# Cross-attention block with layer norms, residuals and a butterfly-factor MLP

A Trainium2 kernel in raw Bass, and a series of changes to it. Each change is traced through the code, then its result is given.

The kernel runs eight batches of 112 queries against 375 keys, in a loop of two trips of three steps followed by two more steps. The sync engine moves context, stacked query and key parts and row maxima by DMA into three-slot buffers; the tensor engine projects, scores and multiplies by V; the scalar engine copies and exponentiates; the vector engine takes maxima, clamps scores and normalizes; the Pool engine expands the MLP weights. PSUM is divided by bank: two for maxima, a ring of three for scores, one for the attention output and two for projections. All order between engines is written by hand as semaphore increments, most of them on finished instructions, and counted waits. After the batches, seven token tiles pass through the output projection, the second layer norm, the Gelu layer and the contraction.

## The inputs

The reference program's inputs, by name, type and shape:

~~~text
x: float32 [8, 112, 256]
ctx_768: float32 [8, 375, 192]
L0_xattn_Wq: float32 [256, 256]
L0_xattn_bq: float32 [256]
L0_xattn_Wk: float32 [192, 256]
L0_xattn_bk: float32 [256]
L0_xattn_Wv: float32 [192, 256]
L0_xattn_bv: float32 [256]
L0_xattn_Wo: float32 [256, 256]
L0_xattn_bo: float32 [256]
L0_ffn_W_exp: float32 [256, 1024]
L0_ffn_b_exp: float32 [1024]
L0_ffn_up_weights: float32 [10, 512, 2, 2]
L0_ffn_up_bias: float32 [1024]
L0_ffn_down_weights: float32 [10, 512, 2, 2]
L0_ffn_W_con: float32 [1024, 256]
L0_ffn_b_con: float32 [256]
L0_ffn_down_bias: float32 [256]
~~~

## The kernel

This version passes the check below. Parts that the changes do not touch are left out, as marked.

~~~python
from contextlib import ExitStack
import concourse.bass as bass
from concourse import mybir
F32 = mybir.dt.float32
BF16 = mybir.dt.bfloat16
I32 = mybir.dt.int32
ALU = mybir.AluOpType
ACT = mybir.ActivationFunctionType
AX = mybir.AxisListType
P = 128
NB, NQ, NKV = 8, 112, 375
C, CKV, H, D = 256, 192, 16, 16
NT = NB * NQ
TILES = NT // P
KC = CKV // 2
KEYS = [(0, 128), (128, 128), (256, 119)]
KP = 384
GH, NG = 4, H // 4
SLOTS, SROW = 6, 6 * D
VW = D + 1
QW = NQ + 1
HID, J = 1024, 8
LOW, HIGH = 7, 3
TW = sum(J * 2 ** (s + 1) for s in range(LOW))
CLAMP = 10000.0
BOUNDED = 9500.0
BOUNDED_BITS = 0x46147000
EPS = 1e-5
MISC = 5
K_PART = [0, 0, 0, 1, 1, 2]
Q_PART = [0, 1, 2, 0, 1, 0]
HALVES = [(0, 4), (4, 3)]
FULL = 6
def program(nc, x, ctx, wq, bq, wk, wv, wo, bo, wexp, fu, fd, cu, cd, upb, wcon, bcon, dbias,
            ident, identb, out):
    es = ExitStack()
    with es:
        def sb(name, shape, dt=F32):
            return es.enter_context(nc.sbuf_tensor(name, shape, dt))
        def sem(name):
            return es.enter_context(nc.semaphore(name))
        psum = es.enter_context(nc.psum_tensor("psum", [P, 8, 512], F32))
        MAXB, RINGB, OB, JB = [0, 1], [2, 3, 4], 5, [6, 7]
# ... lines 44 to 79 left out
        probs = sb("probs", [P, 6, GH, QW])
        o_t, linv = sb("o_t", [P, NG * 4, 32]), sb("linv", [P, NG * 4])
        o_back = sb("o_back", [P, NG, P])
        o_n, mean_v, lsum = sb("o_n", [P, NG, NT]), sb("mean_v", [P, NG, NB]), sb("lsum", [P, NB])
        ltot, isnan, ones = sb("ltot", [P, 1]), sb("isnan", [P, 1]), sb("ones", [P, 1])
        nans = sb("nans", [1, 1])
        bsum = sb("bsum", [P, C])
        nm_dram = nc.dram_tensor("nm_dram", [NB, 2, 8, NQ], BF16).ap()
        S = {n: sem(n) for n in """
            x_in ctx_in0 ctx_in1 ctx_in2 wq_in wk_in wv_in ident_in up_in wexp_in cu_in down_in wcon_in misc_in
            dve_set ln_stats ln_rstd ln_done xt_ready ring_free q_ready qh_done q32_done qr_done qm_done ql_done
            qst_in0 qst_in1 qst_in2 kst_in0 kst_in1 kst_in2 row_in0 row_in1 rep_out rep_in0 rep_in1
            low_up low_dn u_ready u_in up_high down_high pool_step
            k_ready kh_done k_done km_done kl_done v_ready v_done
            dve_passed sp_passed s_ready s_done nm_done nt_ready nt_done dve_step flag_set
            st_ready bounded p_free o_taken o_step sums_taken
            nan_step nan_ready nan_in patched
            ring_ready base_done base2_done o2_ready x1_done st2 rstd2 pool2 xn2_done t2_ready t2_done
            h_ready y_ready y_done y_out
        """.split()}
        ctx_in = [S["ctx_in0"], S["ctx_in1"], S["ctx_in2"]]
        qst_in = [S["qst_in0"], S["qst_in1"], S["qst_in2"]]
        kst_in = [S["kst_in0"], S["kst_in1"], S["kst_in2"]]
        rep_in = [S["rep_in0"], S["rep_in1"]]
        RING0 = 16
        def ring_bank(n):
            return RINGB[n % 3]
        def score_bank(c):
            return ring_bank(RING0 + c)
        def block_of_scores(c):
            return psum[:, score_bank(c), 0:GH * NQ].rearrange("p (h t) -> p h t", h=GH)
        def full(i, u):
            return not isinstance(i, int) or 3 * i + u < FULL
        def steps(engine, step):
            with engine.Fori(0, 2, 1) as i:
                for u in range(3):
                    step(i, u)
            for u in range(2):
                step(2, u)
        block = es.enter_context(nc.Block())
        @block.sync
        def _(sp):
            def load_ctx(b, slot):
                sp.dma_start(ctx_sb[slot][:, :, :], ctx[b]).then_inc(ctx_in[slot], 16)
            def stack_q(b, slot):
                for s in range(SLOTS):
                    sp.dma_start(qst[s * D:(s + 1) * D, slot, :, :],
                                 q_part[Q_PART[s]][:, :, bass.ds(b * NQ, NQ)]).then_inc(qst_in[slot], 16)
            def stack_k(b, slot, parts):
                for s in range(SLOTS):
                    if K_PART[s] in parts:
                        sp.dma_start(kst[s * D:(s + 1) * D, slot, :, 0:NKV],
                                     k_part[K_PART[s]][:, :, :]).then_inc(kst_in[slot], 16)
            def row_of_maxima(b, slot, half):
                sp.dma_start(qst[SROW:SROW + 1, slot, 8 * half:8 * half + 8, :], nmT[half][:, :])\
                    .then_inc(S[f"row_in{half}"], 16)
            def store_maxima(b, half):
                sp.dma_start(nm_dram[b, half], nmT[half][:, :]).then_inc(S["rep_out"], 16)
            def spread_maxima(b, half, turn, first=False):
                if not first:
                    sp.wait_ge(rep_in[1 - half], 16 * (b + half))
                    sp.sem_inc(S["sp_passed"], 1)
                sp.wait_ge(S["rep_out"], 16 * (turn + 1))
                sp.sem_inc(S["sp_passed"], 1)
                src = nm_dram[b, half].rearrange("h t -> (h t)").partition_broadcast(P)
                sp.dma_start(rep[half][:, :, :].rearrange("p h t -> p (h t)"), src).then_inc(rep_in[half], 16)
            sp.dma_start(x_sb[:, :, :], x).then_inc(S["x_in"], 16)
            load_ctx(0, 0)
            sp.dma_start(wv_sb[:, :, :], wv).then_inc(S["wv_in"], 16)
            load_ctx(1, 1)
            sp.dma_start(wcon_sb[:, :, :], wcon).then_inc(S["wcon_in"], 16)
            sp.dma_start(bo_sb[:, :], bo.partition_broadcast(P)).then_inc(S["misc_in"], 16)
            sp.dma_start(bcon_sb[:, :], bcon.partition_broadcast(P)).then_inc(S["misc_in"], 16)
            sp.dma_start(db_sb[:, :], dbias.partition_broadcast(P)).then_inc(S["misc_in"], 16)
            sp.dma_start(upb_sb[:, :], upb).then_inc(S["misc_in"], 16)
            sp.dma_start(wo_sb[:, :, :], wo).then_inc(S["misc_in"], 16)
            sp.wait_ge(S["low_up"], LOW - 1)
            sp.dma_start(table[:, 0:TW], fd).then_inc(S["down_in"], 16)
            sp.wait_ge(S["dve_set"], 1)
            sp.wait_ge(S["kl_done"], 2)
            stack_k(0, 0, (0, 1, 2))
            sp.wait_ge(S["ql_done"], 2)
            stack_q(0, 0)
            sp.wait_ge(S["kl_done"], 4)
            stack_k(1, 1, (0, 1, 2))
            stack_q(1, 1)
            sp.wait_ge(S["ql_done"], 4)
            sp.wait_ge(S["nt_done"], 1)
            row_of_maxima(0, 0, 0)
            store_maxima(0, 0)
            spread_maxima(0, 0, 0, first=True)
            def step(i, u):
                b = 3 * i + u
                s0, s1, s2 = u, (u + 1) % 3, (u + 2) % 3
                if full(i, u):
                    sp.wait_ge(S["v_ready"], 3 * b + 3)
                    sp.sem_inc(S["sp_passed"], 1)
                    load_ctx(b + 2, s2)
                sp.wait_ge(S["nt_done"], 2 * b + 2)
                row_of_maxima(b, s0, 1)
                store_maxima(b, 1)
                if full(i, u):
                    sp.wait_ge(S["st_ready"], 12 * b + 1)
                    sp.sem_inc(S["sp_passed"], 1)
                    stack_q(b + 2, s2)
                    sp.wait_ge(S["kh_done"], 2 * (b + 2) + 2)
                    stack_k(b + 2, s2, (0,))
                sp.wait_ge(S["bounded"], 12 * b + 3)
                sp.sem_inc(S["sp_passed"], 1)
                spread_maxima(b, 1, 2 * b + 1)
                more = full(i, u) or b < NB - 1
                if more:
                    sp.wait_ge(S["nt_done"], 2 * b + 3)
                    row_of_maxima(b + 1, s1, 0)
                    store_maxima(b + 1, 0)
                if full(i, u):
                    sp.wait_ge(S["km_done"], 2 * (b + 2) + 2)
                    stack_k(b + 2, s2, (1,))
                    sp.wait_ge(S["kl_done"], 2 * (b + 2) + 2)
                    stack_k(b + 2, s2, (2,))
                if more:
                    sp.wait_ge(S["bounded"], 12 * b + 6)
                    sp.sem_inc(S["sp_passed"], 1)
                    spread_maxima(b + 1, 0, 2 * b + 2)
            steps(sp, step)
            for t in range(TILES):
                sp.wait_ge(S["y_done"], t + 1)
                sp.dma_start(out[:, t, :], x_sb[:, t, :]).then_inc(S["y_out"], 16)
            sp.wait_ge(S["y_out"], 16 * TILES)
        @block.tensor
        def _(pe):
            mm = nc.tensor.matmul
            def project_k(b, slot, mg, bank):
                for kc in range(2):
                    k = KC + kc
                    last = mm(psum[:, bank, 0:NKV], wk_sb[0:k, kc, mg, :], ctx_sb[slot][0:k, kc, :],
                              start=(kc == 0), stop=(kc == 1))
                last.then_inc(S["k_ready"], 1)
            def project_v(b, slot, c, bank):
                first, n = KEYS[c]
                for kc in range(2):
                    k = KC + kc
                    last = mm(psum[0:n, bank, 0:C], ctx_sb[slot][0:k, kc, first:first + n], wv_sb[0:k, kc, :],
                              start=(kc == 0), stop=(kc == 1))
                last.then_inc(S["v_ready"], 1)
            def score_pair(b, slot, p):
                if not (isinstance(b, int) and 8 * b + p == 0):
                    pe.wait_ge(S["s_done"], 8 * b + p)
                for n in range(2):
                    last = mm(psum[0:NQ, MAXB[n], 0:NKV], qst[0:SROW, slot, 2 * p + n, :],
                              kst[0:SROW, slot, 2 * p + n, 0:NKV], start=True, stop=True)
                last.then_inc(S["s_ready"], 1)
            def transpose_maxima(b, half, bank):
                pe.wait_ge(S["nm_done"], 2 * b + half + 1)
                nc.tensor.transpose(psum[0:8, bank, 0:NQ // 2].bitcast(BF16), negmaxb[:, 8 * half:8 * half + 8],
                                    identb_sb[0:NQ, 0:NQ]).then_inc(S["nt_ready"], 1)
            def scores_t(b, slot, g):
                for c in range(3):
                    pe.wait_ge(S["ring_free"], RING0 + 12 * b + 3 * g + c - 2)
                    for j in range(GH):
                        h = GH * g + j
                        last = mm(block_of_scores(c)[:, j, :], kst[0:SROW + 1, slot, h, P * c:P * c + P],
                                  qst[0:SROW + 1, slot, h, :], start=True, stop=True)
                    last.then_inc(S["st_ready"], 1)
            def times_v(b, slot, g):
                if g == 0:
                    pe.wait_ge(S["o_taken"], b + 1)
                for c in range(3):
                    n = KEYS[c][1]
                    pe.wait_ge(S["ring_free"], RING0 + 12 * b + 3 * g + c + 1)
                    for j in range(GH):
                        last = mm(psum[32 * j:32 * j + VW, OB, P * g:P * g + QW],
                                  v_sb[slot][0:n, c, GH * g + j, :], probs[0:n, (3 * g + c) % 6, j, :],
                                  start=(c == 0), stop=(c == 2))
                    last.then_inc(S["p_free"], 1)
            ring = [0]
            def ring_task():
                n = ring[0]
                ring[0] += 1
                if n >= 3:
                    pe.wait_ge(S["ring_free"], n - 2)
                return ring_bank(n)
            pe.wait_ge(S["wk_in"], 16)
            pe.wait_ge(S["ctx_in0"], 16)
            project_k(0, 0, 0, JB[0])
            project_k(0, 0, 1, JB[1])
            pe.wait_ge(S["ident_in"], 32)
            for t0 in range(0, TILES, 2):
                bank = ring_task()
                n = min(2, TILES - t0)
                for t in range(t0, t0 + n):
                    pe.wait_ge(S["ln_done"], t + 1)
                    for kc in range(2):
                        last = nc.tensor.transpose(psum[:, bank, (2 * (t - t0) + kc) * P:(2 * (t - t0) + kc + 1) * P],
                                                   xn[:, t, kc * P:(kc + 1) * P], ident_sb[:, :])
                last.then_inc(S["xt_ready"], 1)
            pe.wait_ge(S["wq_in"], 32)
            for half in range(2):
                for mg in range(2):
                    bank = ring_task()
                    pe.wait_ge(S["ring_free"], 2 if half == 0 else 4)
                    for kc in range(2):
                        last = mm(psum[:, bank, 0:448], wq_sb[:, kc, mg, :], xnT[:, kc, 448 * half:448 * half + 448],
                                  start=(kc == 0), stop=(kc == 1))
                    last.then_inc(S["q_ready"], 1)
            pe.wait_ge(S["wv_in"], 16)
            pe.wait_ge(S["k_done"], 1)
            project_v(0, 0, 0, JB[0])
# ... lines 288 to 318 left out
            def step(i, u):
                b = 3 * i + u
                s0, s1, s2 = u, (u + 1) % 3, (u + 2) % 3
                proj = full(i, u)
                more = proj or b < NB - 1
                turn1 = i + (u + 1) // 3
                turn2 = i + (u + 2) // 3
                for g in range(NG):
                    if more:
                        if g == 0:
                            pe.wait_ge(qst_in[s1], 16 * SLOTS * (turn1 + 1))
                            pe.wait_ge(kst_in[s1], 16 * SLOTS * (turn1 + 1))
                        score_pair(b + 1, s1, 2 * g)
                    if g == 0:
                        pe.wait_ge(S["row_in0"], 16 * (b + 1))
                    if g == 2:
                        pe.wait_ge(S["row_in1"], 16 * (b + 1))
                    scores_t(b, s0, g)
                    if more:
                        score_pair(b + 1, s1, 2 * g + 1)
                    if g == 0:
                        pe.wait_ge(S["v_done"], 3 * (b + 2) if proj else 3 * NB)
                        transpose_maxima(b, 1, JB[0])
                        if proj:
                            pe.wait_ge(ctx_in[s2], 16 * (turn2 + 1))
                            pe.wait_ge(S["v_done"], 3 * (b + 1) + 2)
                            project_k(b + 2, s2, 0, JB[1])
                    if g == 1:
                        if proj:
                            pe.wait_ge(S["nt_done"], 2 * b + 2)
                            project_k(b + 2, s2, 1, JB[0])
                            pe.wait_ge(S["k_done"], 2 * (b + 2) + 1)
                        elif more:
                            pe.wait_ge(S["v_done"], 3 * NB)
                        if more:
                            transpose_maxima(b + 1, 0, JB[1])
                    if g == 2 and proj:
                        pe.wait_ge(S["k_done"], 2 * (b + 2) + 2)
                        project_v(b + 2, s2, 0, JB[0])
                        pe.wait_ge(S["nt_done"], 2 * (b + 1) + 1)
                        project_v(b + 2, s2, 1, JB[1])
                    times_v(b, s0, g)
                if proj:
                    pe.wait_ge(S["v_done"], 3 * (b + 2) + 1)
                    project_v(b + 2, s2, 2, JB[0])
# ... lines 364 to 377 left out
            def project_out(t):
                if t == 0:
                    pe.wait_ge(S["patched"], 1)
                if t >= 2:
                    pe.wait_ge(S["x1_done"], t - 1)
                for g in range(NG):
                    last = mm(psum[:, JB[t % 2], 0:C], o_n[:, g, t * P:(t + 1) * P], wo_sb[:, g, :],
                              start=(g == 0), stop=(g == NG - 1))
                last.then_inc(S["o2_ready"], 1)
            def transpose_ln(t):
                pe.wait_ge(S["xn2_done"], t + 1)
                if t >= 2:
                    pe.wait_ge(S["t2_done"], t - 1)
                for kc in range(2):
                    last = nc.tensor.transpose(psum[:, MAXB[t % 2], kc * P:(kc + 1) * P],
                                               xn[:, t, kc * P:(kc + 1) * P], ident_sb[:, :])
                last.then_inc(S["t2_ready"], 1)
            def hidden(half):
                t0, n = HALVES[half]
                pe.wait_ge(S["t2_done"], t0 + n)
                for j in range(J):
                    bank = ring_task()
                    for kc in range(2):
                        last = mm(psum[:, bank, 0:n * P], wup[:, kc, j * P:(j + 1) * P],
                                  xnT[:, kc, t0 * P:(t0 + n) * P], start=(kc == 0), stop=(kc == 1))
                    last.then_inc(S["h_ready"], 1)
            def contract(half):
                t0, n = HALVES[half]
                pe.wait_ge(S["ring_free"], RING0 + 12 * NB + 8 + J * (half + 1))
                for t in range(t0, t0 + n):
                    if t >= 2:
                        pe.wait_ge(S["y_done"], t - 1)
                    else:
                        pe.wait_ge(S["x1_done"], TILES)
                    for j in range(J):
                        last = mm(psum[:, JB[t % 2], 0:C], hid[:, half, j, (t - t0) * P:(t - t0 + 1) * P],
                                  wdn[:, j, :], start=(j == 0), stop=(j == J - 1))
                    last.then_inc(S["y_ready"], 1)
            for t in range(4):
                project_out(t)
            pe.wait_ge(S["down_high"], 1)
            pe.wait_ge(S["low_dn"], LOW - 1)
            for n in range(4):
                bank = ring_task()
                for m in range(2):
                    j = 2 * n + m
                    last = mm(psum[:, bank, m * C:(m + 1) * C], low[0][:, P * j:P * j + P], wcon_sb[:, j, :],
                              start=True, stop=True)
                last.then_inc(S["ring_ready"], 1)
            for t in range(4):
                transpose_ln(t)
            pe.wait_ge(S["ring_free"], RING0 + 12 * NB + 4)
            hidden(0)
            for t in range(4, TILES):
                project_out(t)
            for t in range(4, TILES):
                transpose_ln(t)
            contract(0)
            hidden(1)
            contract(1)
        @block.scalar
        def _(act):
            af = nc.scalar.activation
            act.dma_start(ident_sb[:, :], ident).then_inc(S["ident_in"], 16)
            act.dma_start(identb_sb[:, :], identb).then_inc(S["ident_in"], 16)
            act.dma_start(wk_sb[:, :, :, :], wk).then_inc(S["wk_in"], 16)
            act.dma_start(wq_sb[:, :, :, :], wq).then_inc(S["wq_in"], 16)
            act.dma_start(bq_sb[:, :], bq).then_inc(S["wq_in"], 16)
            act.dma_start(table[:, 0:TW], fu).then_inc(S["up_in"], 16)
            act.dma_start(wexp_sb[:, :, :], wexp).then_inc(S["wexp_in"], 16)
            act.dma_start(cu_sb[:, :, :, :, :], cu).then_inc(S["cu_in"], 16)
            act.dma_start(cd_sb[:, :, :, :, :], cd).then_inc(S["wcon_in"], 16)
            def k_high(n, mg, bank):
                act.wait_ge(S["k_ready"], n + 1)
                af(k_part[0][:, mg, :], psum[:, bank, 0:NKV], ACT.Copy).then_inc(S["kh_done"], 1)
            def k_mid(n, mg):
                act.wait_ge(S["k_done"], n + 1)
                af(k_part[1][:, mg, :], k_rest[:, mg, :], ACT.Copy).then_inc(S["km_done"], 1)
            def copy_v(n, slot, c, bank):
                act.wait_ge(S["v_ready"], n + 1)
                m = KEYS[c][1]
                af(v_sb[slot][0:m, c, :, 0:D], psum[0:m, bank, 0:C].rearrange("p (h d) -> p h d", h=H),
                   ACT.Copy).then_inc(S["v_done"], 1)
            def read_ring(out_ap, n, cols, ready, count, func=ACT.Copy):
                act.wait_ge(S[ready], count)
                return af(out_ap, psum[:, ring_bank(n), 0:cols], func)
            k_high(0, 0, JB[0])
            k_high(1, 1, JB[1])
            act.wait_ge(S["wq_in"], 32)
            af(bqs[:, :], bq_sb[:, :], ACT.Copy, scale=0.25).then_inc(S["q32_done"], 1)
            ring = 0
            for t0 in range(0, TILES, 2):
                n = min(2, TILES - t0)
                act.wait_ge(S["xt_ready"], ring + 1)
                af(xnT[:, :, t0 * P:(t0 + n) * P].rearrange("p k (t q) -> p t k q", t=n),
                   psum[:, ring_bank(ring), 0:2 * n * P].rearrange("p (t k q) -> p t k q", t=n, k=2),
                   ACT.Copy).then_inc(S["ring_free"], 1)
                ring += 1
            k_mid(0, 0)
            k_mid(1, 1)
            act.wait_ge(S["q32_done"], 1)
            for n in range(4):
                half, mg = n // 2, n % 2
                act.wait_ge(S["q_ready"], n + 1)
                if n:
                    act.wait_ge(S["ql_done"], n)
                af(q32[:, 0:448], psum[:, ring_bank(ring), 0:448], ACT.Identity, bias=bqs[:, mg:mg + 1],
                   scale=0.25).then_inc(S["q32_done"], 1)
                act.wait_ge(S["q32_done"], n + 2)
                af(q_part[0][:, mg, 448 * half:448 * half + 448], q32[:, 0:448],
                   ACT.Copy).then_inc(S["ring_free"], 1)
                ring += 1
            act.wait_ge(S["dve_set"], 1)
# ... lines 491 to 504 left out
            def step(i, u):
                b = 3 * i + u
                s2 = (u + 2) % 3
                turn1, s1 = i + (u + 1) // 3, (u + 1) % 3
                proj = full(i, u)
                n = 2 * (b + 2)
                for g in range(NG):
                    for c in range(3):
                        m = KEYS[c][1]
                        act.wait_ge(S["st_ready"], 12 * b + 3 * g + c + 1)
                        act.wait_ge(S["bounded"], 12 * b + 3 * g + c + 1)
                        act.wait_ge(S["p_free"], 12 * b + 3 * g + c + 1)
                        af(probs[0:m, (3 * g + c) % 6, :, 0:NQ], block_of_scores(c)[0:m], ACT.Exp)\
                            .then_inc(S["ring_free"], 1)
                    if proj:
                        if g == 0:
                            act.wait_ge(kst_in[s1], 16 * SLOTS * (turn1 + 1))
                            k_high(n, 0, JB[1])
                        if g == 1:
                            k_mid(n, 0)
                            k_high(n + 1, 1, JB[0])
                        if g == 2:
                            k_mid(n + 1, 1)
                            act.wait_ge(S["p_free"], 6 + 12 * b)
                            copy_v(3 * (b + 2), s2, 0, JB[0])
                            copy_v(3 * (b + 2) + 1, s2, 1, JB[1])
                if proj:
                    copy_v(3 * (b + 2) + 2, s2, 2, JB[0])
            steps(act, step)
            ring = RING0 + 12 * NB
            for n in range(4):
                act.wait_ge(S["ring_ready"], n + 1)
                af(wup[:, :, 2 * n * P:2 * (n + 1) * P],
                   psum[:, ring_bank(ring), :].rearrange("p (k m) -> p k m", k=2), ACT.Copy).then_inc(S["ring_free"], 1)
                ring += 1
            for n in range(4):
                act.wait_ge(S["ring_ready"], 5 + n)
                af(wdn[:, 2 * n:2 * n + 2, :].rearrange("p j n -> p (j n)"), psum[:, ring_bank(ring), :],
                   ACT.Copy).then_inc(S["ring_free"], 1)
                ring += 1
            act.wait_ge(S["up_high"], 1)
            for half in range(2):
                w = HALVES[half][1] * P
                for j in range(J):
                    act.wait_ge(S["h_ready"], J * half + j + 1)
                    af(hid[:, half, j, 0:w], psum[:, ring_bank(ring), 0:w], ACT.Gelu,
                       bias=bup[:, j:j + 1]).then_inc(S["ring_free"], 1)
                    ring += 1
        @block.vector
        def _(dve):
            dve.memset(psum[:, OB, :], 1.0).then_inc(S["o_taken"], 1)
            dve.memset(kst[0:SROW, :, :, NKV:KP], 0.0)
            dve.memset(kst[SROW:SROW + 1, :, :, :], 1.0)
            dve.memset(probs[:, :, :, NQ:QW], 1.0 / NKV)
            for v in v_sb:
                dve.memset(v[:, :, :, D:VW], 1.0)
            dve.memset(fz[:, :], 0.0)
            dve.memset(ones[:, :], 1.0)
            dve.memset(mhalf[:, :], -0.5).then_inc(S["dve_set"], 1)
            def layernorm_stats(src, t, sem_name, count):
                dve.bn_stats(stats[:, t, :], src[:, t, :]).then_inc(S[sem_name], 1)
                dve.wait_ge(S[sem_name], count)
                return dve.bn_aggr(agg[:, t, :], stats[:, t, :])
            def normalize(src, t):
                return dve.tensor_scalar(xn[:, t, :], src[:, t, :], agg[:, t, 0:1], rstd[:, t:t + 1],
                                         ALU.subtract, ALU.mult)
            dve.wait_ge(S["x_in"], 16)
            for t in range(TILES):
                layernorm_stats(x_sb, t, "ln_stats", 2 * t + 1).then_inc(S["ln_stats"], 1)
            dve.wait_ge(S["ln_rstd"], 2)
            for t in range(TILES):
                normalize(x_sb, t).then_inc(S["ln_done"], 1)
            def k_rest_of(n, mg, bank):
                dve.wait_ge(S["kh_done"], n + 1)
                dve.tensor_tensor(k_rest[:, mg, :], psum[:, bank, 0:NKV], k_part[0][:, mg, :],
                                  ALU.subtract).then_inc(S["k_done"], 1)
            def k_low(n, mg):
                dve.wait_ge(S["km_done"], n + 1)
                dve.tensor_tensor(k_part[2][:, mg, :], k_rest[:, mg, :], k_part[1][:, mg, :],
                                  ALU.subtract).then_inc(S["kl_done"], 1)
            def pair_max(n, p):
                dve.wait_ge(S["s_ready"], n + 1)
                dve.tensor_reduce(negmax[:, 2 * p:2 * p + 2], psum[0:NQ, MAXB[0]:MAXB[1] + 1, 0:NKV], AX.X, ALU.max,
                                  negate=True).then_inc(S["s_done"], 1)
            def round_maxima(half, pairs):
                dve.wait_ge(S["s_done"], pairs)
                dve.tensor_scalar(negmaxb[:, 8 * half:8 * half + 8], negmax[:, 8 * half:8 * half + 8],
                                  CLAMP, -CLAMP, ALU.min, ALU.max).then_inc(S["nm_done"], 1)
            def take_maxima(n, half, bank):
                dve.wait_ge(S["nt_ready"], n + 1)
                src = psum[0:8, bank, 0:NQ // 2].bitcast(BF16)
                dve.tensor_reduce(fz[0:8, 0:1], src, AX.X, ALU.max, apply_absolute_value=True)\
                    .then_inc(S["dve_step"], 1)
                dve.tensor_copy(nmT[half][:, :], src).then_inc(S["nt_done"], 1)
                dve.wait_ge(S["dve_step"], 2 * n + 1)
                dve.transpose(fzT[:, :], fz[:, :]).then_inc(S["dve_step"], 1)
                dve.wait_ge(S["dve_step"], 2 * n + 2)
                dve.tensor_reduce(flag[0:1, half:half + 1], fzT[0:1, 0:32], AX.X, ALU.max).then_inc(S["flag_set"], 1)
            def bound_scores(b, g):
                half = g // 2
                dve.wait_ge(S["flag_set"], 2 * b + half + 1)
                dve.sem_inc(S["dve_passed"], 1)
                largest = dve.value_load(flag[0:1, half:half + 1].bitcast(I32))
                with dve.If(largest > BOUNDED_BITS):
                    dve.wait_ge(rep_in[half], 16 * (b + 1))
                    lo = rep[half][:, GH * (g % 2):GH * (g % 2) + GH, :]
                    for c in range(3):
                        m = KEYS[c][1]
                        at = block_of_scores(c)[0:m]
                        dve.wait_ge(S["st_ready"], 12 * b + 3 * g + c + 1)
                        dve.scalar_tensor_tensor(out=at, in0=lo[0:m], scalar=-CLAMP, in1=at, op0=ALU.add,
                                                 op1=ALU.max)
                        dve.drain()
                        dve.scalar_tensor_tensor(out=at, in0=lo[0:m], scalar=CLAMP, in1=at, op0=ALU.add,
                                                 op1=ALU.min).then_inc(S["bounded"], 1)
                with dve.Else():
                    dve.sem_inc(S["bounded"], 3)
            k_rest_of(0, 0, JB[0])
            k_rest_of(1, 1, JB[1])
            k_low(0, 0)
            k_low(1, 1)
            for n in range(4):
                half, mg = n // 2, n % 2
                tokens = slice(448 * half, 448 * half + 448)
                dve.wait_ge(S["ring_free"], 4 + n + 1)
                dve.tensor_tensor(qr[:, 0:448], q32[:, 0:448], q_part[0][:, mg, tokens],
                                  ALU.subtract).then_inc(S["qr_done"], 1)
                dve.wait_ge(S["qr_done"], n + 1)
                dve.tensor_copy(q_part[1][:, mg, tokens], qr[:, 0:448]).then_inc(S["qm_done"], 1)
                dve.wait_ge(S["qm_done"], n + 1)
                dve.tensor_tensor(q_part[2][:, mg, tokens], qr[:, 0:448], q_part[1][:, mg, tokens],
                                  ALU.subtract).then_inc(S["ql_done"], 1)
            k_rest_of(2, 0, JB[1])
            k_rest_of(3, 1, JB[0])
# ... lines 639 to 648 left out
            def step(i, u):
                b = 3 * i + u
                proj = full(i, u)
                more = proj or b < NB - 1
                n = 2 * (b + 2)
                for g in range(NG):
                    if g:
                        bound_scores(b, g)
                    if more:
                        pair_max(8 * (b + 1) + 2 * g, 2 * g)
                        pair_max(8 * (b + 1) + 2 * g + 1, 2 * g + 1)
                    if g == 0:
                        dve.wait_ge(S["rep_out"], 16 * (2 * b + 1))
                        take_maxima(2 * b + 1, 1, JB[0])
                        if proj:
                            k_rest_of(n, 0, JB[1])
                    if g == 1:
                        if more:
                            round_maxima(0, 8 * (b + 1) + 4)
                        if proj:
                            k_low(n, 0)
                            k_rest_of(n + 1, 1, JB[0])
                        if more:
                            dve.wait_ge(S["rep_out"], 16 * (2 * b + 1))
                            take_maxima(2 * b + 2, 0, JB[1])
                    if g == 2 and proj:
                        k_low(n + 1, 1)
                if more:
                    round_maxima(1, 8 * (b + 2))
                dve.wait_ge(S["p_free"], 6 + 12 * (b + 1))
                dve.transpose(o_t[:, :, :].rearrange("p a r -> p (a r)"), psum[:, OB, :]).then_inc(S["o_taken"], 1)
                if more:
                    bound_scores(b + 1, 0)
                dve.wait_ge(S["o_taken"], b + 2)
                dve.reciprocal(linv[:, :], o_t[:, :, D]).then_inc(S["o_step"], 1)
                dve.wait_ge(S["o_step"], 4 * b + 1)
                dve.tensor_reduce(lsum[:, bass.ds(b, 1)], linv[:, :], AX.X, ALU.add).then_inc(S["sums_taken"], 1)
                dve.tensor_tensor(o_t[:, :, :], o_t[:, :, :], linv[:, :].unsqueeze(2).to_broadcast([P, NG * 4, 32]),
                                  ALU.mult).then_inc(S["o_step"], 1)
                dve.wait_ge(S["o_step"], 4 * b + 2)
                dve.transpose(o_back[:, :, :].rearrange("p g t -> p (g t)"), o_t[:, :, :].rearrange("p a r -> p (a r)"))\
                    .then_inc(S["o_step"], 1)
                dve.wait_ge(S["o_step"], 4 * b + 3)
                dve.tensor_copy(mean_v[:, :, bass.ds(b, 1)], o_back[:, :, NQ:QW])
                dve.tensor_copy(o_n[:, :, bass.ds(b * NQ, NQ)], o_back[:, :, 0:NQ]).then_inc(S["o_step"], 1)
            steps(dve, step)
            dve.wait_ge(S["sums_taken"], NB)
            dve.wait_ge(S["o_step"], 4 * NB)
            dve.tensor_reduce(ltot[:, :], lsum[:, :], AX.X, ALU.add).then_inc(S["nan_step"], 1)
            dve.wait_ge(S["nan_step"], 1)
            dve.tensor_tensor(isnan[:, :], ltot[:, :], ltot[:, :], ALU.not_equal).then_inc(S["nan_step"], 1)
# ... lines 700 to 707 left out
            with dve.Else():
                dve.sem_inc(S["patched"], 1)
            dve.wait_ge(S["base_done"], 1)
            def residual(t):
                dve.wait_ge(S["o2_ready"], t + 1)
                dve.tensor_tensor(x1[:, t, :], psum[:, JB[t % 2], 0:C], x_sb[:, t, :], ALU.add).then_inc(S["x1_done"], 1)
                dve.wait_ge(S["x1_done"], t + 1)
                layernorm_stats(x1, t, "st2", 2 * t + 1).then_inc(S["st2"], 1)
            def second_norm(t):
                dve.wait_ge(S["rstd2"], t + 1)
                normalize(x1, t).then_inc(S["xn2_done"], 1)
            def take_transposed(t):
                dve.wait_ge(S["t2_ready"], t + 1)
                dve.tensor_copy(xnT[:, :, t * P:(t + 1) * P],
                                psum[:, MAXB[t % 2], 0:C].rearrange("p (k q) -> p k q", k=2)).then_inc(S["t2_done"], 1)
            for t0, n in HALVES:
                for t in range(t0, t0 + n):
# ... lines 725 to 735 left out
        def _(pool):
            tt = nc.gpsimd.tensor_tensor
            steps_done = [0]
            def done(instruction):
                instruction.then_inc(S["pool_step"], 1)
                steps_done[0] += 1
            def wait_steps():
                pool.wait_ge(S["pool_step"], steps_done[0])
            def rsqrt(t0, n, sem_name, count):
                nc.gpsimd.tensor_scalar(vareps[:, t0:t0 + n], agg[:, t0:t0 + n, 1], EPS, None, ALU.add)\
                    .then_inc(S[sem_name], 1)
                pool.wait_ge(S[sem_name], count)
                return tt(rstd[:, t0:t0 + n], vareps[:, t0:t0 + n], mhalf[:, 0:n], ALU.pow)
            def low_stages(down, sem_name):
                at, have, size = 2 * J, table[:, 0:2 * J], 2 * J
                for k in range(1, LOW):
# ... lines 752 to 763 left out
                    if k > 1:
                        pool.wait_ge(S[sem_name], k - 1)
                    tt(o, h, f, ALU.mult).then_inc(S[sem_name], 1)
                    have, at = to[:, 0:size], at + size
            def high_stages(v, width, coeff, down):
                for r in (range(HIGH) if not down else reversed(range(HIGH))):
                    vr = v.rearrange("p (a c b) w -> p a c b w", c=2, b=2 ** r)
                    x0, x1_ = vr[:, :, 0], vr[:, :, 1]
                    shape = [P, J // 2 // 2 ** r, 2 ** r, width]
                    def w(o, i):
                        if down:
                            o, i = i, o
                        return coeff[:, r, :, o, i].rearrange("p (a b) -> p a b", b=2 ** r).unsqueeze(3).to_broadcast(shape)
                    t = [x[:, 0:4 * width].rearrange("p (a b w) -> p a b w", a=shape[1], b=shape[2]) for x in tmp]
                    wait_steps()
                    done(tt(t[0], x0, w(0, 0), ALU.mult))
                    done(tt(t[1], x1_, w(0, 1), ALU.mult))
                    done(tt(t[2], x0, w(1, 0), ALU.mult))
                    wait_steps()
                    done(tt(x1_, x1_, w(1, 1), ALU.mult))
                    done(tt(x0, t[0], t[1], ALU.add))
                    wait_steps()
                    done(tt(x1_, x1_, t[2], ALU.add))
                wait_steps()
            pool.wait_ge(S["dve_set"], 1)
            pool.wait_ge(S["ln_stats"], 2 * TILES)
            rsqrt(0, TILES, "ln_rstd", 1).then_inc(S["ln_rstd"], 1)
            pool.wait_ge(S["up_in"], 16)
            low_stages(False, "low_up")
            pool.wait_ge(S["misc_in"], 16 * MISC)
            done(tt(bsum[:, :], bcon_sb[:, :], db_sb[:, :], ALU.add))
            pool.wait_ge(S["ln_done"], TILES)
            for t in range(TILES):
                last = tt(x_sb[:, t, :], x_sb[:, t, :], bo_sb[:, :], ALU.add)
            last.then_inc(S["base_done"], 1)
            pool.wait_ge(S["cu_in"], 16)
            pool.wait_ge(S["ring_free"], RING0)
            high_stages(u_sb[:, :, :], C + 1, cu_sb, False)
            tt(bup[:, :], u_sb[:, :, C], upb_sb[:, :], ALU.add).then_inc(S["up_high"], 1)
            pool.wait_ge(S["down_in"], 16)
            pool.wait_ge(S["u_ready"], J)
            low_stages(True, "low_dn")
            pool.wait_ge(S["wcon_in"], 32)
            high_stages(wcon_sb[:, :, :], C, cd_sb, True)
            pool.sem_inc(S["down_high"], 1)
            for t in range(TILES):
                pool.wait_ge(S["st2"], 2 * t + 2)
                rsqrt(t, 1, "pool2", t + 1).then_inc(S["rstd2"], 1)
                tt(x_sb[:, t, :], x1[:, t, :], bsum[:, :], ALU.add).then_inc(S["base2_done"], 1)
def low_table(w, down):
    import numpy as np
# ... lines 815 to 827 left out
def high_table(w):
    import numpy as np
    parts = [w[LOW + r].reshape(4 // 2 ** r, 2 ** r, P, 2, 2).transpose(2, 0, 1, 3, 4).reshape(P, 4, 2, 2)
             for r in range(HIGH)]
    return np.stack(parts, axis=1)
def kernel(**inputs):
# ... lines 834 to 839 left out
    def chunked(w, bias, width):
        o = np.zeros((KC + 1, 2, width), f)
        o[0:KC, 0], o[0:KC, 1], o[KC, 1] = w[0:KC], w[KC:], bias
        return o
# ... lines 844 to 873 left out
    args = {k: nc.dram_tensor(f"in_{k}", v.shape, mybir.dt.from_np(v.dtype), kind="ExternalInput").ap()
            for k, v in arrays.items()}
    out = nc.dram_tensor("out", (P, TILES, C), F32, kind="ExternalOutput").ap()
# ... lines 877 to 881 left out
~~~

## The check

Each version is built for the chip and then run in the instruction-level simulator with its race detector on. The run must end, and the outputs must be finite and agree with the reference within bounds. A version can fail by a data race (a PSUM bank conflict among them), a semaphore race, a deadlock, NaN or inf, wrong values, a read of memory that it has not written, or a refusal by the build. The simulator fills memory that was never written with NaN and refuses most reads of bytes that still belong to an earlier tile.

## Change 1, to the kernel above

~~~diff
--- before.py
+++ after.py
@@ -135,10 +135,9 @@
                     .then_inc(S[f"row_in{half}"], 16)
             def store_maxima(b, half):
                 sp.dma_start(nm_dram[b, half], nmT[half][:, :]).then_inc(S["rep_out"], 16)
-            def spread_maxima(b, half, turn, first=False):
-                if not first:
-                    sp.wait_ge(rep_in[1 - half], 16 * (b + half))
-                    sp.sem_inc(S["sp_passed"], 1)
+            def spread_maxima(b, half, turn):
+                sp.wait_ge(rep_in[half], 16 * b)
+                sp.sem_inc(S["sp_passed"], 1)
                 sp.wait_ge(S["rep_out"], 16 * (turn + 1))
                 sp.sem_inc(S["sp_passed"], 1)
                 src = nm_dram[b, half].rearrange("h t -> (h t)").partition_broadcast(P)
@@ -167,7 +166,7 @@
             sp.wait_ge(S["nt_done"], 1)
             row_of_maxima(0, 0, 0)
             store_maxima(0, 0)
-            spread_maxima(0, 0, 0, first=True)
+            spread_maxima(0, 0, 0)
             def step(i, u):
                 b = 3 * i + u
                 s0, s1, s2 = u, (u + 1) % 3, (u + 2) % 3
~~~

The change makes `spread_maxima` wait on `rep_in[half]` at `16 * b` instead of on the other half, and drops the special case for the first call. Two things are to be checked: whether each write of `rep[half]` follows the previous write and the last reads of that buffer, and whether `rep_out` at `16 * (turn + 1)` still proves that the `nm_dram` row being read has landed.

`spread_maxima` writes `rep[half]` once per batch and adds 16 to `rep_in[half]`. Before batch b's write that count must reach `16 * b`, the total of batches 0 to b - 1; the Trainium skill's page "DMA: Bandwidth & Descriptors" states that the full 16 means all data has landed. In `bound_scores` groups 0 and 1 read `rep[0]`, groups 2 and 3 read `rep[1]`, and each group adds 3 to `bounded`. `SP` waits for `12 * b + 3` before writing `rep[1]`, past the `12 * b` that ends batch b - 1, and for `12 * b + 6` before `rep[0]` of batch b + 1. Each write follows the old write and the old reads. The first call asks for 0.

Stores into `nm_dram` alternate halves, so the row for `turn` is store number `turn + 1`. Between one store and the next `SP` passes `sp.wait_ge(S["rep_out"], 16 * (turn + 1))`. A single store is in flight, and that count proves its row.

Verdict: it passes the check.

Result: the version passed the check.

## Change 2, to the kernel above

~~~diff
--- before.py
+++ after.py
@@ -184,8 +184,7 @@
                     stack_q(b + 2, s2)
                     sp.wait_ge(S["kh_done"], 2 * (b + 2) + 2)
                     stack_k(b + 2, s2, (0,))
-                sp.wait_ge(S["bounded"], 12 * b + 3)
-                sp.sem_inc(S["sp_passed"], 1)
+                sp.wait_ge(S["bounded"], 12 * b)
                 spread_maxima(b, 1, 2 * b + 1)
                 more = full(i, u) or b < NB - 1
                 if more:
@@ -199,7 +198,6 @@
                     stack_k(b + 2, s2, (2,))
                 if more:
                     sp.wait_ge(S["bounded"], 12 * b + 6)
-                    sp.sem_inc(S["sp_passed"], 1)
                     spread_maxima(b + 1, 0, 2 * b + 2)
             steps(sp, step)
             for t in range(TILES):
@@ -223,8 +221,7 @@
                               start=(kc == 0), stop=(kc == 1))
                 last.then_inc(S["v_ready"], 1)
             def score_pair(b, slot, p):
-                if not (isinstance(b, int) and 8 * b + p == 0):
-                    pe.wait_ge(S["s_done"], 8 * b + p)
+                pe.wait_ge(S["s_done"], 8 * b + p)
                 for n in range(2):
                     last = mm(psum[0:NQ, MAXB[n], 0:NKV], qst[0:SROW, slot, 2 * p + n, :],
                               kst[0:SROW, slot, 2 * p + n, 0:NKV], start=True, stop=True)
~~~

The change lowers one `bounded` wait on the sync engine to `12 * b`, removes two `sp_passed` increments after `bounded` waits, and makes the wait in `score_pair` unconditional. Two things are to be checked: whether `bounded` at `12 * b` covers the previous batch's last read of `rep[1]` in `bound_scores`, and whether the waits that follow in `spread_maxima` still order its DMA without those increments.

`rep[1]` is read in groups 2 and 3 of `bound_scores`, where `half` is `g // 2`. Each group adds 3 to `bounded`: three completions of the second `scalar_tensor_tensor`, or `dve.sem_inc(S["bounded"], 3)` in the `Else`, which reads no `rep`. Group 3 of batch b - 1 ends at 12 * (b - 1) + 12, which is `12 * b`. The three further counts of the old threshold belong to group 0 of batch b, which reads `rep[0]`. The lower count covers the last read of `rep[1]`; at b = 0 there is none.

Next, `spread_maxima(b, 1, 2 * b + 1)` waits for `rep_in[0]` of 16 * (b + 1) and `rep_out` of 16 * (2b + 2). The call for half 0 of batch b, when b is above 0, has already waited for `rep_in[1]` of 16 * b, so the old write of `rep[1]` has landed. These waits run on the sequencer that issues the DMA, so it cannot be dispatched earlier, with or without the two increments. The new first wait in `score_pair` asks for 0 and passes.

Verdict: it passes the check.

Result: the version passed the check.

## Change 3, to the kernel above

~~~diff
--- before.py
+++ after.py
@@ -552,7 +552,7 @@
                     ring += 1
         @block.vector
         def _(dve):
-            dve.memset(psum[:, OB, :], 1.0).then_inc(S["o_taken"], 1)
+            dve.memset(psum[:, OB, :], 1.0)
             dve.memset(kst[0:SROW, :, :, NKV:KP], 0.0)
             dve.memset(kst[SROW:SROW + 1, :, :, :], 1.0)
             dve.memset(probs[:, :, :, NQ:QW], 1.0 / NKV)
@@ -658,7 +658,8 @@
                         pair_max(8 * (b + 1) + 2 * g, 2 * g)
                         pair_max(8 * (b + 1) + 2 * g + 1, 2 * g + 1)
                     if g == 0:
-                        dve.wait_ge(S["rep_out"], 16 * (2 * b + 1))
+                        dve.wait_ge(S["row_in1"], 16 * b)
+                        dve.wait_ge(S["rep_out"], 16 * (2 * b))
                         take_maxima(2 * b + 1, 1, JB[0])
                         if proj:
                             k_rest_of(n, 0, JB[1])
~~~

The change removes the `o_taken` increment from the memset of `psum[:, OB, :]` and replaces the wait before the odd `take_maxima` with waits on `row_in1` and a lower `rep_out`. Two things are to be checked: whether the new waits cover both DMA reads of `nmT[1]` before it is overwritten, and whether `o_taken` can reach the counts that `times_v` and the vector step await.

Batch b's odd `take_maxima` overwrites `nmT[1]`, last read by two DMAs of batch b - 1. `row_of_maxima` for half 1 adds 16 to `row_in1` per batch, so `16 * b` includes that read. Stores alternate halves, and the one of half 1 of batch b - 1 is number 2b, so `rep_out` of `16 * (2 * b)` includes it. Both reads are covered.

Each batch adds one to `o_taken`, in the transpose of `psum[:, OB, :]`; the memset no longer supplies the first. `times_v` still waits for `b + 1`. In step 0 `PE` finishes group 0 of `scores_t` and parks in `times_v`, with 0 against 1.

`DVE` reaches group 1. If `bound_scores(0, 1)` clamps, it needs `st_ready` of 4, which is also behind that `times_v`; otherwise `pair_max(10, 2)` needs `s_ready` of 11. That increment is `score_pair(1, 1, 2)`, which `PE` issues after that `times_v`. The transpose stands further on in `DVE`'s stream, so the circle closes. `ACT` waits for `st_ready` of 4, and `SP` for `kh_done` of 6 from `ACT`. The vector wait for `b + 2` is also one short, but lies behind the transpose.

Verdict: it deadlocks.

Result: the version deadlocked.

~~~text
DeadlockException: Deadlock detected!
simulate(): machine quiescent with 18 timeline(s) still parked — deadlock:
  core 0 I-167: parked on SemWait { wait: SyncWait { sync_type: semaphore, id: 145, ant_name: Some("kh_done"), wait_mode: sem_ge_reg, wait_value: None, wait_reg: Some("SP_tmp_164") }, receive_overhead_ns: 0 }
  core 0 I-1941: parked on SemWait { wait: SyncWait { sync_type: semaphore, id: 160, ant_name: Some("st_ready"), wait_mode: sem_ge_reg, wait_value: None, wait_reg: Some("Activation_tmp_1937") }, receive_overhead_ns: 4 }
  core 0 I-2597: parked on SemWait { wait: SyncWait { sync_type: semaphore, id: 153, ant_name: Some("s_ready"), wait_mode: sem_ge_reg, wait_value: None, wait_reg: Some("DVE_tmp_2594") }, receive_overhead_ns: 7 }
[cut]
~~~
